# A change to a kernel

A Trainium2 kernel in raw Bass. Each change is traced through the code before it is run; then its result is given, and at the end why.

## The inputs

From the reference program:

~~~python
kernel_name = 'mk_prb_d1_jaxref_r8_ab6775'
_drawn_inputs = setup_inputs
def setup_inputs(seed: int=0):
    np.random.seed(seed)
    _w = jnp.asarray
    def _L0_attn_setup():
        import jax, jax.numpy as jnp
        import numpy as np
        NUM_HEADS = 16
        PAD_ID = 0.0
        key = jax.random.key(seed)
        ks = jax.random.split(key, 9)
        B, T, C = (2, 256, 128)
        x = jax.random.normal(ks[0], (B, T, C), dtype=jnp.float32)
        lim = (6.0 / (C + C)) ** 0.5
        def w(k):
            return jax.random.uniform(k, (C, C), dtype=jnp.float32, minval=-lim, maxval=lim)
        def b(k):
            return jax.random.uniform(k, (C,), dtype=jnp.float32)
        return {'x': x, 'wq_w': w(ks[1]), 'wq_b': b(ks[2]), 'wk_w': w(ks[3]), 'wk_b': b(ks[4]), 'wv_w': w(ks[5]), 'wv_b': b(ks[6]), 'wo_w': w(ks[7]), 'wo_b': b(ks[8])}
    _L0_attn_in = _L0_attn_setup()
    def _L0_ffn_setup():
        import jax, jax.numpy as jnp
        import numpy as np
        N_EXP = 8
        TOP_K = 2
        CAPACITY_FACTOR = 1.25
        key = jax.random.key(seed)
        ks = jax.random.split(key, 5)
        B, T, D = (4, 128, 128)
        H = 4 * D
        E = N_EXP
        x = jax.random.normal(ks[0], (B, T, D), jnp.float32)
        gate_w = jax.random.normal(ks[1], (D, E), jnp.float32) * 0.02
        c_fc = jax.random.normal(ks[2], (E, D, H), jnp.float32) * 0.02
        fc_bias = jnp.zeros((E, 1, H), jnp.float32)
        c_proj = jax.random.normal(ks[3], (E, H, D), jnp.float32) * 0.02
        proj_bias = jnp.zeros((E, 1, D), jnp.float32)
        return dict(x=x, gate_w=gate_w, c_fc=c_fc, fc_bias=fc_bias, c_proj=c_proj, proj_bias=proj_bias)
    _L0_ffn_in = _L0_ffn_setup()
    _d = {'L0_attn_x': _L0_attn_in['x'], 'L0_attn_wq_w': _L0_attn_in['wq_w'], 'L0_attn_wq_b': _L0_attn_in['wq_b'], 'L0_attn_wk_w': _L0_attn_in['wk_w'], 'L0_attn_wk_b': _L0_attn_in['wk_b'], 'L0_attn_wv_w': _L0_attn_in['wv_w'], 'L0_attn_wv_b': _L0_attn_in['wv_b'], 'L0_attn_wo_w': _L0_attn_in['wo_w'], 'L0_attn_wo_b': _L0_attn_in['wo_b'], 'L0_ffn_gate_w': _L0_ffn_in['gate_w'], 'L0_ffn_c_fc': _L0_ffn_in['c_fc'], 'L0_ffn_fc_bias': _L0_ffn_in['fc_bias'], 'L0_ffn_c_proj': _L0_ffn_in['c_proj'], 'L0_ffn_proj_bias': _L0_ffn_in['proj_bias']}
    _x0 = _d['L0_attn_x']
    _d['L0_attn_x'] = jax.random.normal(jax.random.fold_in(jax.random.key(seed), 1), (8, 512, 128), dtype=_x0.dtype)
    del _x0
    return _d
def setup_inputs(seed=0):
    import zlib
    import numpy as np
    out = dict(_drawn_inputs(seed))
    spreads = {'L0_ffn_fc_bias': (0.0, 0.625), 'L0_ffn_proj_bias': (0.0, 0.1)}
    factors = {'L0_attn_wk_b': 8.0}
    for name, (base, spread) in spreads.items():
        noise = np.random.default_rng([zlib.crc32(name.encode()), seed]).standard_normal(out[name].shape)
        drawn = base * np.exp(spread * noise) if base else spread * noise
        out[name] = jnp.asarray(drawn.astype(out[name].dtype))
    for name, factor in factors.items():
        out[name] = (out[name] * factor).astype(out[name].dtype)
    return out
~~~

## The kernel

This version passes the check below. Parts that the changes do not touch are left out, as marked.

~~~python
from contextlib import ExitStack
import concourse.bass as bass
from concourse import mybir
from concourse.alu_op_type import AluOpType as ALU
F32 = mybir.dt.float32
F32R = mybir.dt.float32r
I32 = mybir.dt.int32
ACT = mybir.ActivationFunctionType
AX = mybir.AxisListType
P = 128
B, T, C = 8, 512, 128
H, DH = 16, 8
E, TOPK = 8, 2
HID = 4 * C
N = B * T
CAP = int(1.25 * N * TOPK / E)
SLOTS = E * CAP
NT = N // P
TT = T // P
HC = HID // P
ST = CAP // P
SCALE = float(DH) ** -0.5
EPS = 1e-5
MASKED = -float(2 ** 100)
UH = 8
UNITS = H // UH
GROUPS = 2 * TT
GB = UNITS * GROUPS
LEAD = 8
HALVES = 2 * UNITS
QUAD = 4
STRIP = P // QUAD
ROW_MASK = 3 * DH
ROW_MAX = ROW_MASK + 1
NR_MAX, NR_EXP = ROW_MASK + 1, ROW_MASK + 3
HI, LO = (1, 0), (0, 1)
BIGSLOT = 4.0 * SLOTS
CH = [(0, 512), (512, 512), (1024, 256)]
NCH = len(CH)
KN = TOPK * NT
EXPERTS_AFTER = 3
COMBINED_BY_POOL = 4
N_CONST, N_LATER = 8, 3
WR_DMAS, LOAD_DMAS, MAX_DMAS = 4, 8, 4
ZERO_DMAS = 10
D_FIRST = (LEAD + 4) * 2
D_TURN = GB * 2 + 3
D_EXPERTS_FROM = D_FIRST + EXPERTS_AFTER * D_TURN + D_TURN
GROUPS_BEFORE = (EXPERTS_AFTER + 1) * GB + 4
COMBINED_AT = {GROUPS_BEFORE + 9 + 7 * b: b for b in range(COMBINED_BY_POOL, B - 1)}
class Count:
    def __init__(self, since=0):
        self.count, self.since = 0, since
    def step(self, k=1):
        self.count += k
        self.since += k
    def value(self, k=0):
        return self.count + k
def x_filled(b, g):
    n = b * GB + g
    experts_before = E * HC * NCH if n >= GROUPS_BEFORE else 0
    attn_turned = (n - 2) // GB if n >= 2 else 0
    return 1 + 4 * (n + 1) + (n + 3) // 4 + attn_turned + experts_before
def maxima_taken(m):
    return x_filled(0, 4 * (m - 1)) + 1 if m else 1
BETWEEN = [("rows", 0), ("rows", 1), ("results", 0), ("rows", 2), ("results", 1), ("results", 2)]
D_EXPERT = len(BETWEEN)
def rows_item(e, c):
    return D_EXPERTS_FROM + (NCH + (e - 1) * D_EXPERT + BETWEEN.index(("rows", c)) if e else c)
def results_end(e):
    return D_EXPERTS_FROM + NCH + (e + 1) * D_EXPERT - (NCH if e == E - 1 else 0)
def build(nc, x, wq, wk, wv, gate, wo, bq, bk, bv, bo, c_fc, fcb, c_proj, pjb, ident_d, prefix_d, keys_d, tail_d, out):
    with ExitStack() as ctx:
        def sb(name, shape, dt=F32):
            return ctx.enter_context(nc.sbuf_tensor(name, shape, dt))
        def ps(name, shape=(P, 512)):
            return ctx.enter_context(nc.psum_tensor(name, list(shape), F32))
        def sem(name):
            return ctx.enter_context(nc.semaphore(name))
        q_rows = nc.dram_tensor("q_rows", [B, H, ROW_MASK, T], F32, kind="Internal").ap()
        k_rows = nc.dram_tensor("k_rows", [B, H, ROW_MAX, T], F32, kind="Internal").ap()
        slot_x = nc.dram_tensor("slot_x", [SLOTS, C], F32, kind="Internal").ap()
        slot_y = nc.dram_tensor("slot_y", [SLOTS, C], F32, kind="Internal").ap()
# ... lines 84 to 86 left out
        ones_r = sb("ones_r", [P, P], F32R)
# ... lines 88 to 92 left out
        bv_s, bo_s = sb("bv_s", [P, C]), sb("bo_s", [P, C])
        acc = sb("acc", [P, NT, C])
        xn_all = sb("xn_all", [P, NT, C])
        v_all = sb("v_all", [P, NT, C])
        K = [sb(f"K{u}", [P, 2, T], F32R) for u in range(UNITS)]
        Q = [sb(f"Q{u}", [P, 2, T], F32R) for u in range(UNITS)]
# ... lines 99 to 133 left out
        hot = sb("hot", [P, KN, E], F32R)
# ... lines 135 to 155 left out
        s_xn = sem("s_xn")
        s_tp = sem("s_tp")
        s_bo = sem("s_bo")
# ... lines 159 to 174 left out
        s_prob = sem("s_prob")
        s_slots = sem("s_slots")
        s_put = sem("s_put")
        s_chain = sem("s_chain")
        s_load = [[sem(f"s_load{u}{q}") for q in range(2)] for u in range(UNITS)]
        s_x = sem("s_x")
        s_xd = sem("s_xd")
        s_pv = sem("s_pv")
        s_pvo = sem("s_pvo")
        s_d = sem("s_d")
        s_dd = sem("s_dd")
        s_nm = sem("s_nm")
        s_nq = [sem("s_nq0"), sem("s_nq1")]
        s_vaug = sem("s_vaug")
        s_w = [sem("s_w0"), sem("s_w1")]
        s_xe = sem("s_xe")
        s_xhi = sem("s_xhi")
        s_split = sem("s_split")
        s_zero = sem("s_zero")
        s_slot = sem("s_slot")
        s_get = [sem(f"s_get{b}") for b in range(B)]
        s_comb_p = sem("s_comb_p")
        s_comb = sem("s_comb")
        s_out = sem("s_out")
        x_v = x.rearrange("(n p) c -> p n c", p=P)
        out_v = out.rearrange("(n p) c -> p n c", p=P)
        slot_x_v = slot_x.rearrange("(e s p) c -> e p s c", s=ST, p=P)
        slot_y_v = slot_y.rearrange("(e s p) c -> e p s c", s=ST, p=P)
        def rows(t, b, k=0, n=TT):
            return t[:, bass.ds(b * TT + k, n), :]
        def wait(eng, s, value):
            if value > 0:
                eng.wait_ge(s, value)
        def each_batch(step):
            for b in range(B):
                step(b, b % 2)
        def each_turn(turn):
            for b in range(B):
                turn(b, b == EXPERTS_AFTER, b == B - 1)
        def gathered(b, n):
            n += (b % 4) * TOPK * TT
            return xn_all[:, n, :] if b < 4 else hid_f[:, n * C:(n + 1) * C]
        block = ctx.enter_context(nc.Block())
        @block.sync
        def _(sp):
            def load_x(b):
                sp.dma_start(rows(acc, b), rows(x_v, b)).then_inc(s_xin[b], 16)
            load_x(0)
            sp.dma_start(ident[:], ident_d).then_inc(s_ident, 16)
# ... lines 224 to 227 left out
            sp.dma_start(wvg_s[:, C:C + E], gate).then_inc(s_const, 16)
            sp.dma_start(bv_s[:], bv.to_broadcast([P, C])).then_inc(s_const, 16)
            sp.dma_start(bo_s[:], bo.to_broadcast([P, C])).then_inc(s_const, 16)
            for b in range(2, B):
                load_x(b)
            for t, src in ((prefix, prefix_d), (keys, keys_d), (wo_s, wo)):
                sp.dma_start(t[:], src).then_inc(s_later, 16)
            def write_stacks(b, q):
                sp.wait_ge(s_lo, b * 2 + 2)
                for w, stack in ((0, q_rows), (1, k_rows)):
                    three = stack[b, :, 0:ROW_MASK, :].rearrange("h (c r) t -> h c (r t)", r=3)
                    sp.dma_start(three[:, :, 0:2 * T], parts[w, q].rearrange("p s t -> p (s t)")).then_inc(s_wr[b], 16)
                    sp.dma_start(three[:, :, 2 * T:3 * T], parts[w, q][:, HI[w], :]).then_inc(s_wr[b], 16)
            def load_quad(b, u, q):
                h0 = u * UH + QUAD * q
                if u == 0 and q == 0:
                    sp.wait_ge(s_wr[b], WR_DMAS * 16)
                    sp.wait_ge(s_wm[b % 2], b // 2 * 16 + 16)
                for h in range(QUAD):
                    for tile, stack, n in ((Q[u], q_rows, ROW_MASK), (K[u], k_rows, ROW_MAX)):
                        sp.dma_start(tile[STRIP * h:STRIP * h + n, q, :].bitcast(F32), stack[b, h0 + h]
                                     ).then_inc(s_load[u][q], 16)
            def max_rows(u, q, m):
                sp.wait_ge(s_xd, maxima_taken(m))
                for h in range(QUAD):
                    at = STRIP * h + ROW_MAX
                    sp.dma_start(Q[u][at:at + 2, q, :].bitcast(F32), nmT[q][2 * h:2 * h + 2, :].bitcast(F32)
                                 ).then_inc(s_nq[q], 16)
# ... lines 256 to 260 left out
                write_stacks(b, b % 2)
            load_quad(0, 0, 1)
            for b in range(6, B):
                write_stacks(b, b % 2)
                load_quad(0, 1, b % 2)
            for q in range(2):
                max_rows(0, q, q)
            def load_rows(e):
                sp.dma_start(xe[:], slot_x_v[e]).then_inc(s_xe, 16)
            def load_expert(e):
                q = e % 2
                sp.dma_start(wfc[q][:], c_fc[e]).then_inc(s_w[q], 16)
                sp.dma_start(wpj[q][:], c_pj_v[e]).then_inc(s_w[q], 16)
                sp.dma_start(fcb_s[q][:], fcb[e]).then_inc(s_w[q], 16)
                sp.dma_start(pjb_s[q][:], pjb[e].to_broadcast([P, C])).then_inc(s_w[q], 16)
            def experts():
                sp.wait_ge(s_put, KN * 16)
                load_rows(0)
                for e in range(E):
                    if e < E - 1:
                        sp.wait_ge(s_dd, rows_item(e, NCH - 1) + 1)
                        load_rows(e + 1)
                    sp.wait_ge(s_dd, results_end(e))
                    sp.dma_start(slot_y_v[e], ye[:]).then_inc(s_slot, 16)
                    if e + 2 < E:
                        load_expert(e + 2)
            c_pj_v = c_proj.rearrange("e (h p) c -> e p h c", p=P)
            def turn(b, with_experts, last):
                m = b * HALVES + 2
                if b == B - 2:
                    sp.wait_ge(s_x, x_filled(b, 3))
                    take_pool(0, 2)
                if last:
                    max_rows(1, 0, m)
                    max_rows(1, 1, m + 1)
                    take_pool(2, COMBINED_BY_POOL)
                    return
                sp.wait_ge(s_x, x_filled(b, 3))
                load_quad(b + 1, 0, 0)
                max_rows(1, 0, m)
# ... lines 301 to 314 left out
            def put_out(b):
                sp.dma_start(rows(out_v, b), rows(acc, b)).then_inc(s_out, 16)
            def take_pool(start, stop):
                for b in range(start, stop):
                    sp.wait_ge(s_comb_p, b + 1)
                    put_out(b)
            each_turn(turn)
            for b in range(COMBINED_BY_POOL, B):
                sp.wait_ge(s_comb, b + 1 - COMBINED_BY_POOL)
                put_out(b)
            sp.wait_ge(s_out, B * 16)
        @block.gpsimd
        def _(pool):
            for tile in (*Q, *K):
                nc.gpsimd.memset(tile[:].bitcast(F32), 1.0).then_inc(s_ones, 1)
            pool.wait_ge(s_const, N_CONST * 16)
            pool.wait_ge(s_later, N_LATER * 16)
            nc.gpsimd.memset(ones_r[:].bitcast(F32), 1.0)
            nc.gpsimd.tensor_copy(prefix_r[:], prefix[:]).then_inc(s_prefix, 1)
            def front(b, q):
                pool.wait_ge(s_xn, b + 1)
                pool.wait_ge(s_xT, b + 1)
                wait(pool, s_wm[q], b // 2 * 16)
                if b > 0:
                    add_bv(b - 1)
                nc.gpsimd.tensor_scalar(mrow[q][:], xT[q][0:1, :], 0.0, MASKED, ALU.is_equal, ALU.mult).then_inc(s_mask, 1)
                pool.wait_ge(s_mask, b + 1)
                pool.dma_start(k_rows[bass.ds(b, 1), :, ROW_MASK, :], mrow[q][:, None, :].bitcast(F32).to_broadcast([1, H, T])
                               ).then_inc(s_wm[q], 16)
            def add_bv(b):
                pool.wait_ge(s_ve, b * 2 + 2)
                nc.gpsimd.tensor_tensor(rows(v_all, b), rows(v_all, b), bv_s[:, None, :].to_broadcast([P, TT, C]), ALU.add)
            each_batch(front)
            add_bv(B - 1)
            for n in range(2):
                nc.gpsimd.memset(v_aug[n][:], 0.0).then_inc(s_fill, 1)
                pool.wait_ge(s_fill, 1 + 3 * n)
                for q in range(2):
                    va = v_aug[n][:].rearrange("p j (u r) c -> p (j u) r c", u=UNITS)
                    nc.gpsimd.memset(va[:, :, 4 * q:4 * q + 4, 16 + q], 1.0).then_inc(s_fill, 1)
            steps = [0]
            def link(ins):
                ins.then_inc(s_slots, 1)
                steps[0] += 1
                pool.wait_ge(s_slots, steps[0])
            pool.wait_ge(s_ranks, 1)
            pool.wait_ge(s_scan, 1)
            flat = [t.rearrange("p n e -> p (n e)") for t in (scan[:], total[:], rank[:], hot[:].bitcast(F32))]
            link(nc.gpsimd.tensor_tensor(flat[0], flat[0], flat[1], ALU.subtract))
            link(nc.gpsimd.tensor_tensor(flat[2], flat[0], flat[2], ALU.add))
            nc.gpsimd.tensor_tensor(scan[:], hot[:].bitcast(F32), keys[:, None, E:2 * E].to_broadcast([P, KN, E]), ALU.mult)
            link(nc.gpsimd.tensor_tensor(flat[2], flat[2], flat[3], ALU.mult))
            for half in (4, 2, 1):
                nc.gpsimd.tensor_tensor(rank[:, :, 0:half], rank[:, :, 0:half], rank[:, :, half:2 * half], ALU.add)
                link(nc.gpsimd.tensor_tensor(scan[:, :, 0:half], scan[:, :, 0:half], scan[:, :, half:2 * half], ALU.add))
            r_at, r_base = rank[:, :, 0], scan[:, :, 0]
            link(nc.gpsimd.tensor_scalar(keep[:], r_at, float(CAP), None, ALU.is_lt))
            link(nc.gpsimd.tensor_tensor(slot_f[:], r_at, keep[:], ALU.mult))
            link(nc.gpsimd.tensor_tensor(slot_f[:], slot_f[:], r_base, ALU.add))
            nc.gpsimd.tensor_copy(get_i[:], slot_f[:])
            link(nc.gpsimd.tensor_scalar(put_f[:], keep[:], -BIGSLOT, BIGSLOT, ALU.mult, ALU.add))
            link(nc.gpsimd.tensor_tensor(put_f[:], put_f[:], slot_f[:], ALU.add))
            pool.wait_ge(s_prob, 1)
            nc.gpsimd.tensor_tensor(wgt[:], prob[:], keep[:], ALU.mult)
            link(nc.gpsimd.tensor_copy(put_i[:], put_f[:]))
            for b in range(B):
                pool.wait_ge(s_wr[b], WR_DMAS * 16)
            per = SLOTS * C // P // ZERO_DMAS
            nc.gpsimd.memset(hid_f[:, 0:per], 0.0).then_inc(s_fill, 1)
            pool.wait_ge(s_xn, B)
            nc.gpsimd.tensor_tensor(acc[:], acc[:], bo_s[:, None, :].to_broadcast([P, NT, C]), ALU.add).then_inc(s_bo, 1)
            pool.wait_ge(s_fill, 7)
            for h in range(ZERO_DMAS):
                pool.dma_start(slot_x.rearrange("(p h r) c -> h p (r c)", p=P, h=ZERO_DMAS)[h], hid_f[:, 0:per]
                               ).then_inc(s_zero, 16)
                pool.wait_ge(s_zero, h * 16 + 16)
            for k in range(TOPK):
                for n in range(NT):
                    col = k * NT + n
                    pool.indirect_dma_start(slot_x, bass.IndirectOffsetOnAxis(ap=put_i[:, col:col + 1], axis=0),
                                            xn_all[:, n, :], None, bounds_check=SLOTS - 1, oob_is_err=False
                                            ).then_inc(s_put, 16)
            for e in range(E):
                q = e % 2
                pool.wait_ge(s_w[q], e // 2 * 64 + 64)
                wide = "p (h c) -> p h c"
                nc.gpsimd.tensor_tensor(wfc_parts[q][0][:].rearrange(wide, c=P), wfc[q][:].rearrange(wide, c=P),
                                        ones[:, None, :].to_broadcast([P, HC, P]), ALU.mult).then_inc(s_split, 1)
                pool.wait_ge(s_split, e * 2 + 1)
                nc.gpsimd.tensor_tensor(wfc_parts[q][1][:], wfc[q][:], wfc_parts[q][0][:].bitcast(F32), ALU.subtract
                                        ).then_inc(s_split, 1)
            def combine(b):
                pool.wait_ge(s_get[b], TOPK * TT * 16)
                got = xn_all[:, b * TOPK * TT:(b + 1) * TOPK * TT, :].rearrange("p (k n) c -> p k n c", k=TOPK)
                weights = wgt[:].rearrange("p (k n) -> p k n", k=TOPK)[:, :, b * TT:(b + 1) * TT]
                for k in range(TOPK):
                    last = nc.gpsimd.tensor_tensor(got[:, k], got[:, k],
                                                   weights[:, k, :, None].to_broadcast([P, TT, C]), ALU.mult)
                link(last)
                link(nc.gpsimd.tensor_tensor(rows(acc, b), rows(acc, b), got[:, 0], ALU.add))
                nc.gpsimd.tensor_tensor(rows(acc, b), rows(acc, b), got[:, 1], ALU.add).then_inc(s_comb_p, 1)
            pool.wait_ge(s_slot, E * 16 + 16)
            for b in range(B):
                for k in range(TOPK):
                    for n in range(TT):
                        col = k * NT + b * TT + n
                        pool.indirect_dma_start(gathered(b, k * TT + n), None, slot_y,
                                                bass.IndirectOffsetOnAxis(ap=get_i[:, col:col + 1], axis=0),
                                                bounds_check=SLOTS - 1, oob_is_err=False).then_inc(s_get[b], 16)
                        if 0 < b <= COMBINED_BY_POOL and (k, n) == (0, 2):
                            combine(b - 1)
        @block.scalar
        def _(act):
            def high(b, q):
                if b > 1:
                    act.wait_ge(s_wr[b - 2], WR_DMAS * 16)
                for w, bias in ((0, bq_s), (1, bk_s)):
                    act.wait_ge(s_qk, b * 2 + w + 1)
                    nc.scalar.activation(parts[w, q][:, HI[w], :].bitcast(F32R), bQK[w][:], ACT.Identity, bias=bias[:]
                                         ).then_inc(s_hi, 1)
            def values(b):
                for h in range(2):
                    act.wait_ge(s_vg, b * 2 + h + 1)
                    pv = bD[h][:, 0, 0:2 * (C + E)].rearrange("p (n c) -> p n c", n=2)
                    nc.scalar.copy(rows(v_all, b, 2 * h, 2), pv[:, :, 0:C])
                    nc.scalar.copy(rows(logit, b, 2 * h, 2), pv[:, :, C:C + E]).then_inc(s_ve, 1)
            def front(b, q):
                act.wait_ge(s_var, b + 1)
                if b == 0:
                    act.wait_ge(s_eps, 1)
                nc.scalar.activation(std[q][:], mv[q][:, :, 1], ACT.Sqrt, bias=eps[:]).then_inc(s_std, 1)
                if b > 0:
                    high(b - 1, 1 - q)
                    values(b - 1)
                act.wait_ge(s_tp, b + 1)
                wait(act, s_vg, (b - 1) * 2)
                wait(act, s_mask, b - 1)
                nc.scalar.copy(xT[q], bX[q][:]).then_inc(s_xT, 1)
            each_batch(front)
# ... lines 454 to 461 left out
            def next_x():
                act.wait_ge(s_x, x.value(1))
                return bX[x.value() % 3]
            def taken(ins):
                ins.then_inc(s_xd, 1)
                x.step()
            def maxima(m, q):
                wait(act, s_nq[q], m // 2 * (MAX_DMAS * 16))
                taken(nc.scalar.copy(nmT[q][:], next_x()[0:8, :]))
            def group(b, g, last=False, first=False):
# ... lines 472 to 480 left out
                for i in range(QUAD):
                    if i == 0:
                        wait(act, s_pv, n - 1)
                    if i == 3 and g == 2 and not first:
                        take_attnT()
                    taken(nc.scalar.activation(probs[:, (g % 2) * 4 + i, :], next_x()[:], ACT.Exp, scale=SCALE))
            def take_attnT():
                taken(nc.scalar.copy(attnT[:], next_x()[:]))
            def fill_v(b):
                wait(act, s_pv, (b - 1) * GB)
                if b == 0:
                    act.wait_ge(s_fill, 6)
                va = v_aug[b % 2][:].rearrange("p j (u r) c -> p (j u) r c", u=UNITS)
                vs = rows(v_all, b).rearrange("p j (u r c) -> p (j u) r c", u=UNITS, c=DH)
                for q in range(2):
                    last = nc.scalar.copy(va[:, :, 4 * q:4 * q + 4, DH * q:DH * (q + 1)], vs[:, :, 4 * q:4 * q + 4, :])
                last.then_inc(s_vaug, 1)
            def sums(unit):
                act.wait_ge(s_pv, (unit + 1) * GROUPS)
                nc.scalar.copy(pv_s[:], bPV[:]).then_inc(s_pvo, 1)
            def experts():
                for e in range(E):
                    q = e % 2
                    for c, (c0, w) in enumerate(CH):
                        item = rows_item(e, c)
                        act.wait_ge(s_d, item + 1)
                        nc.scalar.copy(xeT[0][:, c0:c0 + w], bD[item % 2][:, 0, 0:w]).then_inc(s_xhi, 1)
                    for hc in range(HC):
                        for c, (c0, w) in enumerate(CH):
                            taken(nc.scalar.activation(hid[:, hc, c0:c0 + w], next_x()[:, 0:w], ACT.Gelu,
                                                       bias=fcb_s[q][:, hc:hc + 1]))
# ... lines 512 to 515 left out
            def turn(b, with_experts, last):
                for g in range(4, GB):
                    group(b, g, last)
                if last:
                    sums(b * UNITS + 1)
                    take_attnT()
                    return
                for g in range(4):
                    group(b + 1, g)
                if with_experts:
                    experts()
            each_turn(turn)
        @block.vector
        def _(dve):
            chain = [0]
            def link(ins):
                ins.then_inc(s_chain, 1)
                chain[0] += 1
                dve.wait_ge(s_chain, chain[0])
            F = 2
            def moments(b, q):
                dve.wait_ge(s_xin[b], 16)
                for k in range(TT):
                    last = nc.vector.bn_stats(stats[q][:, k, :], rows(acc, b, k, 1).rearrange("p n c -> p (n c)"))
                last.then_inc(s_chain, 1)
                dve.wait_ge(s_chain, b * F + 1 if b == 0 else b * F)
                for k in range(TT):
                    last = nc.vector.bn_aggr(mv[q][:, k, :], stats[q][:, k, :])
                last.then_inc(s_var, 1)
            def norm(b, q):
                dve.wait_ge(s_std, b + 1)
                nc.vector.reciprocal(rstd[q][:], std[q][:]).then_inc(s_chain, 1)
                dve.wait_ge(s_chain, (b + 1) * F if b == B - 1 else (b + 1) * F + 1)
                for k in range(TT):
                    last = nc.vector.tensor_scalar(rows(xn_all, b, k, 1).rearrange("p n c -> p (n c)"),
                                                   rows(acc, b, k, 1).rearrange("p n c -> p (n c)"),
                                                   mv[q][:, k, 0:1], rstd[q][:, k:k + 1], ALU.subtract, ALU.mult)
                last.then_inc(s_xn, 1)
            def late(b, q):
                for w, bias in ((0, bq_s), (1, bk_s)):
                    dve.wait_ge(s_hi, b * 2 + w + 1)
                    nc.vector.scalar_tensor_tensor(out=parts[w, q][:, LO[w], :].bitcast(F32R), in0=bQK[w][:], scalar=bias[:],
                                                   in1=parts[w, q][:, HI[w], :], op0=ALU.add, op1=ALU.subtract).then_inc(s_lo, 1)
            def front(b, q):
                if b < B - 1:
                    moments(b + 1, 1 - q)
                norm(b, q)
                if b > 0:
                    late(b - 1, 1 - q)
# ... lines 565 to 569 left out
            chain[0] = B * F
            dve.wait_ge(s_later, N_LATER * 16)
            lg = logit[:]
            hot_k = hot[:].rearrange("p (k n) e -> p k n e", k=TOPK)
            wide = [P, NT, E]
            dve.wait_ge(s_ve, 2 * B)
            for k in range(TOPK):
                link(nc.vector.tensor_reduce(top[:, k, :], lg, AX.X, ALU.max))
# ... lines 578 to 591 left out
            def chained(ins):
                ins.then_inc(s_chain, 1)
                own.step()
                dve.wait_ge(s_chain, own.value())
            def bank():
                return bD[d.value() % 2]
            def take():
                dve.wait_ge(s_d, d.value(1))
            def scores_max(s):
                q, k = (s // TT) % 2, s % TT
                for pair in range(2):
                    take()
                    nc.vector.tensor_reduce(nmax[q][:, k, 2 * pair:2 * pair + 2], bank()[:], AX.X, ALU.max, negate=True
                                            ).then_inc(s_dd, 1)
                    d.step()
                if k == TT - 1:
                    dve.wait_ge(s_dd, d.value())
                    chained(nc.vector.tensor_copy(nmhl[q][:, :, :, 0], nmax[q][:]))
                    nc.vector.tensor_tensor(nmhl[q][:, :, :, 1], nmax[q][:], nmhl[q][:, :, :, 0].bitcast(F32), ALU.subtract
                                            ).then_inc(s_nm, 1)
            def normalise(u):
                take()
                src = bank()[:, 0, :].rearrange("p (k c) -> p k c", c=P)
                sums = bank()[:, 0, :].rearrange("p (kg c) -> p kg c", c=32)[:, :, 2 * DH:2 * DH + 2]
                chained(nc.vector.reciprocal(rsum[:].rearrange("p k g q -> p (k g) q"), sums))
                for q in range(2):
                    o = attn[:, :, u * 64 + q * 32:u * 64 + (q + 1) * 32].rearrange("p k (g c) -> p k g c", c=DH)
                    i0 = src.rearrange("p k (g c) -> p k g c", c=32)[:, :, :, DH * q:DH * (q + 1)]
                    last = nc.vector.tensor_tensor(o, i0, rsum[:, :, :, q:q + 1].to_broadcast([P, TT, 4, DH]), ALU.mult)
                last.then_inc(s_dd, 1)
                d.step()
            def take_out(b):
                dve.wait_ge(s_bo, 1)
                take()
                nc.vector.tensor_tensor(rows(acc, b), bank()[:, 0, :].rearrange("p (k c) -> p k c", c=C), rows(acc, b), ALU.add
                                        ).then_inc(s_dd, 1)
                d.step()
            def experts():
                def rows_in(e, c):
                    c0, w = CH[c]
                    dve.wait_ge(s_xhi, e * NCH + c + 1)
                    nc.vector.tensor_tensor(xeT[1][:, c0:c0 + w], bank()[:, 0, 0:w], xeT[0][:, c0:c0 + w].bitcast(F32),
                                        ALU.subtract).then_inc(s_dd, 1)
                    d.step()
                def results(e, c):
                    if c == 0:
                        dve.wait_ge(s_slot, e * 16 + 16)
                    take()
                    c0, w = CH[c]
                    k0, nk = c0 // P, w // P
                    nc.vector.tensor_tensor(ye[:, k0:k0 + nk, :], bank()[:, 0, 0:w].rearrange("p (k c) -> p k c", c=C),
                                            pjb_s[e % 2][:, None, :].to_broadcast([P, nk, C]), ALU.add).then_inc(s_dd, 1)
                    d.step()
                for c in range(NCH):
                    rows_in(0, c)
                for e in range(E - 1):
                    for kind, c in BETWEEN:
                        if kind == "rows":
                            rows_in(e + 1, c)
                        else:
                            results(e, c)
                for c in range(NCH):
                    results(E - 1, c)
            def combine(b):
                dve.wait_ge(s_get[b], TOPK * TT * 16)
                dve.wait_ge(s_dd, d.value())
                for k in range(TOPK):
                    for n in range(TT):
                        t, col = b * TT + n, k * NT + b * TT + n
                        last = nc.vector.scalar_tensor_tensor(out=acc[:, t, :], in0=gathered(b, k * TT + n),
                                                              scalar=wgt[:, col:col + 1], in1=acc[:, t, :], op0=ALU.mult,
                                                              op1=ALU.add)
                    if k == 0:
                        chained(last)
                last.then_inc(s_comb, 1)
            def group(b, g, last=False, first=False):
                if not last or g + LEAD < GB:
                    scores_max((g + LEAD) % UH)
                if g == 1 and not first:
                    normalise(1)
                if g == 3 and not first:
                    take_out(b - 1)
                if g == GROUPS + 1:
                    normalise(0)
                if b * GB + g in COMBINED_AT:
                    combine(COMBINED_AT[b * GB + g])
            scores_max(0)
            dve.wait_ge(s_gexp, 1)
            chained(nc.vector.tensor_scalar(kmax[:], gap[:], 1.0, None, ALU.add))
            chained(nc.vector.reciprocal(prob[:, 0:NT], kmax[:]))
            nc.vector.tensor_tensor(prob[:, NT:KN], prob[:, 0:NT], gap[:], ALU.mult).then_inc(s_prob, 1)
            dve.wait_ge(s_ranks, 1)
            for e in range(E):
                last = nc.vector.tensor_tensor_scan(scan[:, :, e], ones[:, 0:KN], total[:, :, e], 0.0, ALU.mult, ALU.add)
# ... lines 686 to 690 left out
            def turn(b, with_experts, last):
                for g in range(4, GB):
                    group(b, g, last)
                if last:
                    dve.wait_ge(s_dd, d.value())
                    normalise(1)
                    take_out(b)
# ... lines 698 to 703 left out
            each_turn(turn)
        @block.tensor
        def _(pe):
            def products(b, q):
                pe.wait_ge(s_xT, b + 1)
                pe.wait_ge(s_const, N_CONST * 16)
                for w, weights in ((0, wq_s), (1, wk_s)):
                    wait(pe, s_lo, b * 2 - 1 + w)
                    nc.tensor.matmul(bQK[w][:], weights[:], xT[q], start=True, stop=True).then_inc(s_qk, 1)
                for h in range(2):
                    wait(pe, s_ve, b * 2 - 1 + h)
                    for n in range(2):
                        k = 2 * h + n
                        last = nc.tensor.matmul(bD[h][:, 0, n * (C + E):(n + 1) * (C + E)], xT[q][:, k * P:(k + 1) * P], wvg_s[:],
                                                start=True, stop=True)
                    last.then_inc(s_vg, 1)
            def front(b, q):
                if b > 0:
                    products(b - 1, 1 - q)
                pe.wait_ge(s_xn, b + 1)
                wait(pe, s_xT, b - 1)
                for k in range(TT):
                    last = nc.tensor.transpose(bX[q][:, k * P:(k + 1) * P], rows(xn_all, b, k, 1).rearrange("p n c -> p (n c)"),
                                               ident[:])
                last.then_inc(s_tp, 1)
            pe.wait_ge(s_ident, 16)
            each_batch(front)
            products(B - 1, 1)
            d = Count()
            def free():
                wait(pe, s_dd, d.value(-1))
                return bD[d.value() % 2]
            def done(ins):
                ins.then_inc(s_d, 1)
                d.step()
            def strip(tile, q, h, rows_used, cols=slice(0, T)):
                return tile[STRIP * h:STRIP * h + rows_used, q, cols]
            x = Count()
            def next_x():
                wait(pe, s_xd, x.value(-2))
                return bX[x.value() % 3]
            def filled(ins):
                ins.then_inc(s_x, 1)
                x.step()
            def scores_for_max(b, u, s, pair):
                q, k = s // TT, s % TT
                if k == 0 and pair == 0:
                    pe.wait_ge(s_load[u][q], b * (LOAD_DMAS * 16) + LOAD_DMAS * 16)
                to = free()
                for n in range(2):
                    h = 2 * pair + n
                    rows_used = slice(STRIP * h, STRIP * h + NR_MAX)
                    last = nc.tensor.matmul(to[:, n, :], Q[u][rows_used, q, k * P:(k + 1) * P], K[u][rows_used, q, :],
                                            start=True, stop=True)
                done(last)
            def maxima(m, q):
                pe.wait_ge(s_nm, m + 1)
                to = next_x()
                for k in range(TT):
                    last = nc.tensor.transpose(to[0:8, k * P:(k + 1) * P],
                                               nmhl[q][:, k, :, :].rearrange("p h s -> p (h s)").bitcast(F32), ident[:])
                filled(last)
            def scores(b, g, h):
                u, q, j = g // GROUPS, (g % GROUPS) // 4, g % 4
                if j == 0 and h == 0:
                    pe.wait_ge(s_nq[q], (b * UNITS + u) * (MAX_DMAS * 16) + MAX_DMAS * 16)
                rows_used = slice(STRIP * h, STRIP * h + NR_EXP)
                filled(nc.tensor.matmul(next_x()[:], K[u][rows_used, q, j * P:(j + 1) * P], Q[u][rows_used, q, :],
                                        start=True, stop=True))
                if h == QUAD - 1:
                    exp_done[b * GB + g] = x.value()
            exp_done = {}
            def with_v(b, g):
                u, q, j = g // GROUPS, (g % GROUPS) // 4, g % 4
                pe.wait_ge(s_xd, exp_done[b * GB + g])
                if g == 0:
                    pe.wait_ge(s_vaug, b + 1)
                if g % GROUPS == 0:
                    wait(pe, s_pvo, b * UNITS + u)
                for h in range(QUAD):
                    last = nc.tensor.matmul(bPV[32 * h:32 * h + 32, :], v_aug[b % 2][:, j, u * UH + QUAD * q + h, :],
                                            probs[:, (g % 2) * 4 + h, :], start=(g % GROUPS == 0),
                                            stop=(g % GROUPS == GROUPS - 1))
                last.then_inc(s_pv, 1)
            def turned(src, to, n=TT):
                for k in range(n):
                    last = nc.tensor.transpose(to[:, k * P:(k + 1) * P], src(k), ident[:])
                return last
            def output_sums(b, u):
                pe.wait_ge(s_pvo, b * UNITS + u + 1)
                done(turned(lambda k: pv_s[:, k * P:(k + 1) * P], free()[:, 0, :]))
            def project(x_since):
                pe.wait_ge(s_xd, x.value(-x_since))
                to = free()
                for k in range(TT):
                    last = nc.tensor.matmul(to[:, 0, k * P:(k + 1) * P], attnT[:, k * P:(k + 1) * P], wo_s[:], start=True,
                                            stop=True)
                done(last)
            def attn_turned(since=2):
                pe.wait_ge(s_dd, d.value(-since))
                filled(turned(lambda k: attn[:, k, :], next_x()))
            def group(b, g, last=False, first=False):
                def ahead(pair):
                    head = g + LEAD
                    if head < GB:
                        scores_for_max(b, head // UH, head % UH, pair)
                    elif not last:
                        scores_for_max(b + 1, 0, head - GB, pair)
                if g % 4 == 1 and not (last and g // 4 == 3):
                    maxima(b * HALVES + g // 4 + 1, (g // 4 + 1) % 2)
                scores(b, g, 0)
                ahead(0)
                scores(b, g, 1)
                ahead(1)
                scores(b, g, 2)
                if g > 0:
                    with_v(b, g - 1)
                elif not first:
                    with_v(b - 1, GB - 1)
                if g == 1 and not first:
                    output_sums(b - 1, 1)
                if g == 2 and not first:
                    attn_turned()
                if g == 3 and not first:
                    project(4)
                if g == GROUPS + 1:
                    output_sums(b, 0)
                scores(b, g, 3)
            def experts():
                def rows_in(e, c):
                    pe.wait_ge(s_xe, e * 16 + 16)
                    c0, w = CH[c]
                    done(turned(lambda k: xe[:, c0 // P + k, :], free()[:, 0, :], w // P))
                    return d.value()
                def up(e, chunks):
                    q = e % 2
                    pe.wait_ge(s_split, e * 2 + 2)
                    for hc in range(HC):
                        for c, (c0, w) in enumerate(CH):
                            if hc == 0:
                                pe.wait_ge(s_xhi, e * NCH + c + 1)
                            hi, lo = (t[:, hc * P:(hc + 1) * P] for t in wfc_parts[q])
                            to = next_x()[:, 0:w]
                            nc.tensor.matmul(to, lo, xeT[0][:, c0:c0 + w], start=True, stop=False)
                            nc.tensor.matmul(to, hi, xeT[0][:, c0:c0 + w], start=False, stop=False)
                            if hc == 0:
                                pe.wait_ge(s_dd, chunks[c])
                            filled(nc.tensor.matmul(to, hi, xeT[1][:, c0:c0 + w], start=False, stop=True))
                            gelu_done[c] = x.value()
                gelu_done = [0] * NCH
                def down(e, c):
                    c0, w = CH[c]
                    pe.wait_ge(s_xd, gelu_done[c])
                    to = free()
                    for k in range(w // P):
                        for hc in range(HC):
                            last = nc.tensor.matmul(to[:, 0, k * P:(k + 1) * P], hid[:, hc, c0 + k * P:c0 + (k + 1) * P],
                                                    wpj[e % 2][:, hc, :], start=(hc == 0), stop=(hc == HC - 1))
                    done(last)
                chunks = [rows_in(0, c) for c in range(NCH)]
                for e in range(E - 1):
                    up(e, chunks)
                    chunks = []
                    for kind, c in BETWEEN:
                        if kind == "rows":
                            chunks.append(rows_in(e + 1, c))
                        else:
                            down(e, c)
                up(E - 1, chunks)
                for c in range(NCH):
                    down(E - 1, c)
            pe.wait_ge(s_ve, 2 * B)
            for pair in range(2):
                scores_for_max(0, 0, 0, pair)
            pe.wait_ge(s_lo, 2 * B)
            for _ in range(6):
                nc.tensor.matmul(bPV[:], ident[:], rows(xn_all, B - 1).rearrange("p n c -> p (n c)"), start=True, stop=True)
            pe.wait_ge(s_prefix, 1)
            pe.wait_ge(s_xT, B)
            pe.wait_ge(s_hot, 1)
            hot_f = hot[:].rearrange("p n e -> p (n e)")
            nc.tensor.matmul(bX[1][:], prefix_r[:], hot_f, start=True, stop=True)
            nc.tensor.matmul(bPV[:], ones_r[:], hot_f, start=True, stop=True).then_inc(s_rank, 1)
            def keep_clock(n):
                for _ in range(n):
                    nc.tensor.matmul(bPV[:], ones_r[:], hot_f, start=True, stop=True)
            for s in range(1, LEAD):
                if s == 2:
                    pe.wait_ge(s_ranks, 1)
                for pair in range(2):
                    if s >= 2:
                        keep_clock(3)
                    scores_for_max(0, 0, s, pair)
                if s == 5:
                    maxima(0, 0)
            keep_clock(4)
            for g in range(4):
                group(0, g, first=True)
            def turn(b, with_experts, last):
                for g in range(4, GB):
                    group(b, g, last)
                if last:
                    with_v(b, GB - 1)
                    output_sums(b, 1)
                    attn_turned(0)
                    project(0)
                    return
                for g in range(4):
                    group(b + 1, g)
                if with_experts:
                    experts()
            each_turn(turn)
def kernel(L0_attn_x, L0_attn_wq_w, L0_attn_wq_b, L0_attn_wk_w, L0_attn_wk_b, L0_attn_wv_w, L0_attn_wv_b, L0_attn_wo_w,
# ... lines 917 to 920 left out
    def turned(w):
        return np.ascontiguousarray(np.asarray(w).T)
    tail = np.zeros((5, 2, T), np.float32)
    tail[0:2, 0] = 1.0
# ... lines 925 to 927 left out
    ins = {
# ... lines 929 to 938 left out
        "keys": np.tile(keys, (P, 1)),
# ... lines 940 to 943 left out
    for name, a in ins.items():
        a = np.ascontiguousarray(a)
        arrays[f"in_{name}"] = a
        args.append(nc.dram_tensor(f"in_{name}", a.shape, mybir.dt.from_np(a.dtype), kind="ExternalInput").ap())
    out = nc.dram_tensor("out_0", [N, C], F32, kind="ExternalOutput").ap()
# ... lines 949 to 952 left out
~~~

## The check

Each version is built for the chip and then run in the instruction-level simulator with its race detector on. The run must end, and the outputs must be finite and agree with the reference within bounds. A version can fail by a data race, a semaphore race, a deadlock, NaN or inf, wrong values, a read of memory that it has not written, or a refusal by the build. The simulator fills memory that was never written with NaN and refuses most reads of bytes that still belong to an earlier tile.

## Change 1, to the kernel above

~~~diff
--- before.py
+++ after.py
@@ -26,7 +26,7 @@
 UNITS = H // UH
 GROUPS = 2 * TT
 GB = UNITS * GROUPS
-LEAD = 8
+LEAD = 7
 HALVES = 2 * UNITS
 QUAD = 4
 STRIP = P // QUAD
@@ -47,7 +47,7 @@
 D_TURN = GB * 2 + 3
 D_EXPERTS_FROM = D_FIRST + EXPERTS_AFTER * D_TURN + D_TURN
 GROUPS_BEFORE = (EXPERTS_AFTER + 1) * GB + 4
-COMBINED_AT = {GROUPS_BEFORE + 9 + 7 * b: b for b in range(COMBINED_BY_POOL, B - 1)}
+COMBINED_AT = {GROUPS_BEFORE + 13 + 7 * b: b for b in range(COMBINED_BY_POOL, B - 1)}
 class Count:
     def __init__(self, since=0):
         self.count, self.since = 0, since
@@ -276,10 +276,12 @@
             def experts():
                 sp.wait_ge(s_put, KN * 16)
                 load_rows(0)
+                sp.wait_ge(s_dd, rows_item(0, NCH - 1) + 1)
+                load_rows(1)
                 for e in range(E):
-                    if e < E - 1:
-                        sp.wait_ge(s_dd, rows_item(e, NCH - 1) + 1)
-                        load_rows(e + 1)
+                    if e + 2 < E:
+                        sp.wait_ge(s_dd, rows_item(e + 1, NCH - 1) + 1)
+                        load_rows(e + 2)
                     sp.wait_ge(s_dd, results_end(e))
                     sp.dma_start(slot_y_v[e], ye[:]).then_inc(s_slot, 16)
                     if e + 2 < E:
@@ -381,19 +383,24 @@
                 pool.wait_ge(s_wr[b], WR_DMAS * 16)
             per = SLOTS * C // P // ZERO_DMAS
             nc.gpsimd.memset(hid_f[:, 0:per], 0.0).then_inc(s_fill, 1)
-            pool.wait_ge(s_xn, B)
-            nc.gpsimd.tensor_tensor(acc[:], acc[:], bo_s[:, None, :].to_broadcast([P, NT, C]), ALU.add).then_inc(s_bo, 1)
             pool.wait_ge(s_fill, 7)
             for h in range(ZERO_DMAS):
                 pool.dma_start(slot_x.rearrange("(p h r) c -> h p (r c)", p=P, h=ZERO_DMAS)[h], hid_f[:, 0:per]
                                ).then_inc(s_zero, 16)
-                pool.wait_ge(s_zero, h * 16 + 16)
+                wait(pool, s_zero, h * 16)
+            pool.wait_ge(s_xn, B)
+            pool.wait_ge(s_zero, ZERO_DMAS * 16)
             for k in range(TOPK):
                 for n in range(NT):
                     col = k * NT + n
+                    wait(pool, s_put, (col - 1) * 16)
                     pool.indirect_dma_start(slot_x, bass.IndirectOffsetOnAxis(ap=put_i[:, col:col + 1], axis=0),
                                             xn_all[:, n, :], None, bounds_check=SLOTS - 1, oob_is_err=False
                                             ).then_inc(s_put, 16)
+                    if col < 2 * B and col % 2 == 1:
+                        b = col // 2
+                        nc.gpsimd.tensor_tensor(rows(acc, b), rows(acc, b), bo_s[:, None, :].to_broadcast([P, TT, C]),
+                                                ALU.add).then_inc(s_bo, 1)
             for e in range(E):
                 q = e % 2
                 pool.wait_ge(s_w[q], e // 2 * 64 + 64)
@@ -418,6 +425,10 @@
                 for k in range(TOPK):
                     for n in range(TT):
                         col = k * NT + b * TT + n
+                        if k * TT + n >= 2:
+                            pool.wait_ge(s_get[b], (k * TT + n - 1) * 16)
+                        elif b > 0:
+                            pool.wait_ge(s_get[b - 1], (TOPK * TT - 1 + k * TT + n) * 16)
                         pool.indirect_dma_start(gathered(b, k * TT + n), None, slot_y,
                                                 bass.IndirectOffsetOnAxis(ap=get_i[:, col:col + 1], axis=0),
                                                 bounds_check=SLOTS - 1, oob_is_err=False).then_inc(s_get[b], 16)
@@ -621,7 +632,7 @@
                 last.then_inc(s_dd, 1)
                 d.step()
             def take_out(b):
-                dve.wait_ge(s_bo, 1)
+                dve.wait_ge(s_bo, b + 1)
                 take()
                 nc.vector.tensor_tensor(rows(acc, b), bank()[:, 0, :].rearrange("p (k c) -> p k c", c=C), rows(acc, b), ALU.add
                                         ).then_inc(s_dd, 1)
@@ -730,6 +741,7 @@
             each_batch(front)
             products(B - 1, 1)
             d = Count()
+            hot_f = hot[:].rearrange("p n e -> p (n e)")
             def free():
                 wait(pe, s_dd, d.value(-1))
                 return bD[d.value() % 2]
@@ -809,6 +821,8 @@
                         scores_for_max(b, head // UH, head % UH, pair)
                     elif not last:
                         scores_for_max(b + 1, 0, head - GB, pair)
+                    else:
+                        nc.tensor.matmul(free()[:, 1, :], ones_r[:], hot_f, start=True, stop=True)
                 if g % 4 == 1 and not (last and g // 4 == 3):
                     maxima(b * HALVES + g // 4 + 1, (g // 4 + 1) % 2)
                 scores(b, g, 0)
@@ -881,7 +895,6 @@
             pe.wait_ge(s_prefix, 1)
             pe.wait_ge(s_xT, B)
             pe.wait_ge(s_hot, 1)
-            hot_f = hot[:].rearrange("p n e -> p (n e)")
             nc.tensor.matmul(bX[1][:], prefix_r[:], hot_f, start=True, stop=True)
             nc.tensor.matmul(bPV[:], ones_r[:], hot_f, start=True, stop=True).then_inc(s_rank, 1)
             def keep_clock(n):
@@ -892,7 +905,7 @@
                     pe.wait_ge(s_ranks, 1)
                 for pair in range(2):
                     if s >= 2:
-                        keep_clock(3)
+                        keep_clock(8 if (s, pair) == (2, 0) else 3)
                     scores_for_max(0, 0, s, pair)
                 if s == 5:
                     maxima(0, 0)
~~~

### Trace

1. The hunks in order:
   - `LEAD = 7`: scores-for-max run seven heads ahead. It touches `D_FIRST`, `bD`, `s_d`, `s_dd`, `nmax`, `nmhl`, `s_nm`.
   - `COMBINED_AT`: the offset goes from 9 to 13.
   - SP `experts`: `load_rows` is issued one expert earlier (`xe`, `s_xe`, `s_dd`).
   - Pool zeroing: the wait after DMA h falls to `h * 16`. A full wait follows later.
   - Pool puts: a wait `s_put >= (col - 1) * 16` is added. The bias add to `acc` is split per batch, one `s_bo` each.
   - Pool gathers: waits on `s_get[b]` and `s_get[b - 1]` are added.
   - `take_out`: waits for `s_bo >= b + 1`.
   - PE: `hot_f` is defined earlier; a filler matmul goes into `free()[:, 1, :]`; the first `keep_clock` becomes 8.

2. Does `LEAD` 7 keep the item count? Steps 0 to 6 give 14 items and the first four groups give 8, so 22, equal to `D_FIRST = (7+4)*2`. A turn gives 32+3 = 35. `D_EXPERTS_FROM` = 22+4*35 = 162, and 14 + 68*2 + 4*3 = 162 also. In the last turn PE emits for g = 4..8 and Vector tests `g + LEAD < GB`, the same groups. `(g + LEAD) % UH` at g=9 is 0, matching `head - GB` = 0. Vector's initial loop is left out, so its bound is not visible.

3. Does a maximum arrive in time? `maxima(1,1)` runs at the start of g=1 and waits for `s_nm` 2. Step 7, the last for q=1, is issued in g=0, so PE has already issued what Vector needs. In general, maximum m needs head 4m+3, issued at g=4m-4, and is transposed at g=4m-3. The next write of the same `nmhl` belongs to g=4m+4. Vector reaches it after `s_d` from a matmul behind those transposes, and matmuls complete in program order. `maxima_taken(1)` = 5+1 = 6: one maximum, four scores, one maximum. It does not depend on `LEAD`.

4. Do the moved combines come after `take_out`? 68+13+28 = 109 is (6,13), 116 is (7,4), 123 is (7,11). `take_out` of 4, 5 and 6 is at (5,3), (6,3) and (7,3). All come first on Vector, and `combine` waits for `s_dd` at `d.value()`. The combines wait for Pool's gathers, which need nothing from later PE work.

5. Can `xe` be overwritten early, or SP stall? Load 1 waits for `rows_item(0,2)+1` = F+3, with F=162. At e=0, load 2 waits for F+7 and the store for `results_end(0)` = F+9. At middle e=3 the pair is F+25 and F+27. At e=5 load 7 is issued, and e=6 and 7 issue none, so eight in all. Each wait follows the subtraction that follows ACT's copy after `s_d`, so PE has read `xe`. Each later `results(e,0)` needs the store of e-1, issued one iteration before. No cycle; `s_xe` has one load in flight.

6. Does the filler matmul hit a bank still being read? `free()` waits for `s_dd >= d-1`, so item d-2, the last user of that pair, is consumed. The write is 512 fp32 columns, one bank. Vector may be reading item d-1 in the other pair. No `done` follows, so the next item takes the same pair in PE order. Later items, from `output_sums` and `project`, use half 0, as do `normalise` and `take_out`. `hot` has 64*8 = 512 columns and is F32R like `ones_r`; both were read by the earlier `s_rank` matmul. No printed line rewrites either.

7. Are the split bias adds ordered? Columns 1,3,...,15 cover b=0..7. They follow `pool.wait_ge(s_xn, B)`, after Vector's last `norm` read of `acc`. `take_out(b)` waits for the b+1 adds, all made by one engine on matching rows. The puts read `xn_all`, not `acc`. The longer `keep_clock` run stays after `s_ranks` and rewrites `bPV` on the same engine.

8. What can meet the new zeroing wait? Before, `pool.wait_ge(s_zero, h * 16 + 16)` let one DMA out at a time. Now h=0 has no wait. DMA 1 is issued with DMA 0 still out, then Pool waits for 16 while up to 32 increments may arrive. DMAs 0 and 1 write different `h` slices and nothing makes one wait for the other. The Trainium skill's DMA page says a DMA's count comes from sixteen engines finishing independently, and that two DMAs in flight on one semaphore can fill an earlier DMA's count between them. So 16 need not mean DMA 0. At h=5 the wait is 80 with six issued; at h=9 it is 144 with ten issued.

9. Does a later line make it harmless? `pool.wait_ge(s_zero, ZERO_DMAS * 16)` is the full 160, so every zero lands before the first put. That protects the bytes of `slot_x`. It does not order DMA 1's increments against the earlier wait for 16, nor fix which increments meet it.

10. The puts have the same form. At col=2 the wait is 16 with two puts out; at col=33 it is 512 with 33 issued; at col=63 it is 992 with 63 issued. SP's `s_put` wait for `KN * 16` is the full count, so expert inputs are safe. The throttle waits remain ambiguous.

11. The gathers repeat it. For item 2 of a batch the wait is `s_get[b] >= 16` with two issued; for item 7 it is 96 with seven issued. At the next batch's item 0 it is 112 of a possible 128; at item 1 it is the full 128. Both `combine` functions wait for 128, so gathered values are safe. Issue on one Pool queue does not close the middle waits, since the page denies completion order from the queue.

12. Forecast: arithmetic, banks and data dependencies hold, and no deadlock appears. The first exposed fault is `wait(pool, s_zero, h * 16)` at h=1, met by increments of either of two unordered DMAs; `s_put` and `s_get` follow. Values should survive because full waits come after, so the likely failure is a semaphore race. A detector that treats one Pool queue's increments as ordered would let this pass, which leaves real doubt.

Verdict before the run: it fails with a semaphore race (chance of passing: 42 in 100).

### Result

The version failed with a semaphore race.

~~~text
SemaphoreRace: Pool (I-781) waits for semaphore $166 s_zero >= 16, which can be met by Pool (I-778) (incremented it to 16) and also by Pool (I-779) (incremented it to 32): on hardware the wait may pass after either.
~~~

## Trying a fix

Step 8 found it: I-778 is zeroing DMA 0 (`s_zero` to 16), I-779 is DMA 1 (to 32), and I-781 is the h=1 wait for 16. Steps 10 and 11 name the same slip on `s_put` and `s_get`. Alternating two semaphores keeps two DMAs out, one per semaphore.

~~~diff
--- before.py
+++ after.py
@@ -175,5 +175,5 @@
         s_prob = sem("s_prob")
         s_slots = sem("s_slots")
-        s_put = sem("s_put")
+        s_put = [sem(f"s_put{i}") for i in range(2)]
         s_chain = sem("s_chain")
         s_load = [[sem(f"s_load{u}{q}") for q in range(2)] for u in range(UNITS)]
@@ -191,7 +191,7 @@
         s_xhi = sem("s_xhi")
         s_split = sem("s_split")
-        s_zero = sem("s_zero")
+        s_zero = [sem(f"s_zero{i}") for i in range(2)]
         s_slot = sem("s_slot")
-        s_get = [sem(f"s_get{b}") for b in range(B)]
+        s_get = [[sem(f"s_get{b}_{i}") for i in range(2)] for b in range(B)]
         s_comb_p = sem("s_comb_p")
         s_comb = sem("s_comb")
@@ -275,5 +275,6 @@
                 sp.dma_start(pjb_s[q][:], pjb[e].to_broadcast([P, C])).then_inc(s_w[q], 16)
             def experts():
-                sp.wait_ge(s_put, KN * 16)
+                for s in s_put:
+                    sp.wait_ge(s, KN // 2 * 16)
                 load_rows(0)
                 sp.wait_ge(s_dd, rows_item(0, NCH - 1) + 1)
@@ -386,16 +387,17 @@
             pool.wait_ge(s_fill, 7)
             for h in range(ZERO_DMAS):
+                wait(pool, s_zero[h % 2], h // 2 * 16)
                 pool.dma_start(slot_x.rearrange("(p h r) c -> h p (r c)", p=P, h=ZERO_DMAS)[h], hid_f[:, 0:per]
-                               ).then_inc(s_zero, 16)
-                wait(pool, s_zero, h * 16)
+                               ).then_inc(s_zero[h % 2], 16)
             pool.wait_ge(s_xn, B)
-            pool.wait_ge(s_zero, ZERO_DMAS * 16)
+            for s in s_zero:
+                pool.wait_ge(s, ZERO_DMAS // 2 * 16)
             for k in range(TOPK):
                 for n in range(NT):
                     col = k * NT + n
-                    wait(pool, s_put, (col - 1) * 16)
+                    wait(pool, s_put[col % 2], col // 2 * 16)
                     pool.indirect_dma_start(slot_x, bass.IndirectOffsetOnAxis(ap=put_i[:, col:col + 1], axis=0),
                                             xn_all[:, n, :], None, bounds_check=SLOTS - 1, oob_is_err=False
-                                            ).then_inc(s_put, 16)
+                                            ).then_inc(s_put[col % 2], 16)
                     if col < 2 * B and col % 2 == 1:
                         b = col // 2
@@ -412,5 +414,6 @@
                                         ).then_inc(s_split, 1)
             def combine(b):
-                pool.wait_ge(s_get[b], TOPK * TT * 16)
+                for s in s_get[b]:
+                    pool.wait_ge(s, TOPK * TT // 2 * 16)
                 got = xn_all[:, b * TOPK * TT:(b + 1) * TOPK * TT, :].rearrange("p (k n) c -> p k n c", k=TOPK)
                 weights = wgt[:].rearrange("p (k n) -> p k n", k=TOPK)[:, :, b * TT:(b + 1) * TT]
@@ -427,10 +430,10 @@
                         col = k * NT + b * TT + n
                         if k * TT + n >= 2:
-                            pool.wait_ge(s_get[b], (k * TT + n - 1) * 16)
+                            pool.wait_ge(s_get[b][n % 2], (k * TT + n) // 2 * 16)
                         elif b > 0:
-                            pool.wait_ge(s_get[b - 1], (TOPK * TT - 1 + k * TT + n) * 16)
+                            pool.wait_ge(s_get[b - 1][n % 2], TOPK * TT // 2 * 16)
                         pool.indirect_dma_start(gathered(b, k * TT + n), None, slot_y,
                                                 bass.IndirectOffsetOnAxis(ap=get_i[:, col:col + 1], axis=0),
-                                                bounds_check=SLOTS - 1, oob_is_err=False).then_inc(s_get[b], 16)
+                                                bounds_check=SLOTS - 1, oob_is_err=False).then_inc(s_get[b][n % 2], 16)
                         if 0 < b <= COMBINED_BY_POOL and (k, n) == (0, 2):
                             combine(b - 1)
@@ -665,5 +668,6 @@
                     results(E - 1, c)
             def combine(b):
-                dve.wait_ge(s_get[b], TOPK * TT * 16)
+                for s in s_get[b]:
+                    dve.wait_ge(s, TOPK * TT // 2 * 16)
                 dve.wait_ge(s_dd, d.value())
                 for k in range(TOPK):
~~~

Each DMA is issued only after the one two places earlier has landed, so no semaphore has two in flight. Final counts are 80 per `s_zero`, 512 per `s_put` and 64 per `s_get`, matching 5, 32 and 4 DMAs. Ten semaphores are added. A left-out use of the old names, or a data fault hidden behind the first message, remains possible; the printed uses are all converted, so a pass is likely. Chance of passing: 83 in 100.

The patched version passed the check.

The run confirms the patched version as a whole, in the check and not on a chip; no hunk was tested alone. The patch cures the fault: two DMAs can still be in flight in the zeroing, put and gather loops, and no part of the change is given up. It costs ten semaphores. The failing run reported only `s_zero`, so the races on `s_put` and `s_get` rest on the trace.

## Why change 1 failed

Where a wait counts a DMA's increment, an increment that it does not count is safe only if it is ordered after the wait or after the increments that the wait counts. The second DMA's is neither: it is issued before the wait, and the Trainium skill's DMA page says that sixteen engines finish independently. The original `pool.wait_ge(s_zero, h * 16 + 16)` let only one zeroing DMA be in flight; puts and gathers were waited for only by their full counts.

On a chip the early wait likely harms no data, since it only throttles: the failing version's `pool.wait_ge(s_zero, ZERO_DMAS * 16)` still demands all 160 before the first put. Not run on a chip.

The trace in hindsight. The forecast was right. Steps 8 and 9 decided it, with the same wait and the same two DMAs that the message names. Step 2 left Vector's initial loop open because its lines are left out. The doubt in step 12, that one Pool queue's increments might count as ordered, is settled for these DMAs: the checker does not order them. Steps 10 and 11 named the same form in `s_put` and `s_get`.

To carry over. When a change lets a second DMA go out before the wait for the first, check whether both increment the same semaphore: any wait below the full issued count is then ambiguous unless the increments that it does not count are ordered after the wait or after the increments that it counts. Without such an order, a DMA that must be waited for by its own count while another is in flight needs a semaphore that the other does not increment; DMAs that are never in flight together may take turns on one, as in the patch. DMAs waited for only by their full count, as the puts on `s_put` before the change, may share one.
